# Two-layer graph attention with layer norm, masking and a gated residual

A Trainium2 kernel in raw Bass, and a series of changes to it. Each change is traced through the code, then its result is given.

The kernel takes graphs in pairs, and a full trip of `body` works on three of them: pair `i` (layer 0 and the layer-1 query and key projections), pair `b`, one older (the values and the first part of the layer-1 attention), and pair `c`, two older (the rest of the attention, the gate and the output). `pipeline` issues three trips straight, then a loop of two trips per turn, then three trips that drain. The sync queue moves data, the tensor engine multiplies into eight shared PSUM banks, and the scalar, vector and Pool engines do the exponentials, maxima, masks and sums. Buffers such as `M1`, `V`, `X1`, `QS` and `KS` exist twice and are picked by the parity of the pair, and `count` turns a pair into the semaphore value that a wait needs. Only semaphores order one engine against another; the Trainium skill (PSUM — Partial Sum Buffer) adds that matmuls complete in program order, that the scalar and vector queues are strict FIFO, and that an increment attached to an instruction fires on its completion.

## The inputs

The reference program's inputs, by name, type and shape:

~~~text
x: float32 [32, 256, 256]
adj: int32 [32, 256, 256]
L0_gnn_W: float32 [256, 256]
L0_gnn_a: float32 [512, 1]
L1_gnn_Wq: float32 [256, 256]
L1_gnn_Wk: float32 [256, 256]
L1_gnn_Wv: float32 [256, 256]
L1_gnn_Wg: float32 [256, 512]
L1_gnn_bg: float32 [256]
~~~

## The kernel

This version passes the check below. Parts that the changes do not touch are left out, as marked.

~~~python
import concourse.bass as bass
from concourse import mybir
from contextlib import ExitStack
def gnn_kernel(nc: bass.Bass, x, adj, w0, a0, wq, wk, wv, wg, bg, out):
    f32, f32r, bf16, i32 = mybir.dt.float32, mybir.dt.float32r, mybir.dt.bfloat16, mybir.dt.int32
    ALU = mybir.AluOpType
    ACT = mybir.ActivationFunctionType
    B, N, F = x.shape
    P = 128
    NH = 8
    DK = F // NH
    PAIRS = B // 2
    T = 2 * N // P
    NT = 2 * N
    FT = F // P
    HG = P // DK
    UN = 2 * NH
    NEG = -1e30
    BIG = 3e38
    SLOPE = 0.2
    EPS = 1e-5
    EMAX = 1e18
    SCALE = float(DK) ** -0.5
    KR = 3 * DK
    KM = KR + 2
    FIRST = 3
    PTS = 6
# ... lines 28 to 31 left out
    with ctx:
        def sb(name, shape, dt):
            return ctx.enter_context(nc.sbuf_tensor(name, shape, dt))
        def sem(name):
            return ctx.enter_context(nc.semaphore(name))
        def sems(name, n):
            return [sem(f"{name}{k}") for k in range(n)]
# ... lines 39 to 49 left out
        X = sb("X", [P, T, F], f32)
        ADJ = sb("ADJ", [P, T, N], i32)
        CL = sb("CL", [P, T, N], bf16)
        CLT = sb("CLT", [P, T, N], bf16)
        M1 = [sb(f"M1_{k}", [P, T, N], bf16) for k in range(2)]
        MN = [sb(f"MN_{k}", [P, T, N], bf16) for k in range(2)]
        XN = sb("XN", [P, T, F], f32)
        HTh, HTl = sb("HTh", [P, FT, NT], f32r), sb("HTl", [P, FT, NT], f32r)
        WH = sb("WH", [P, T, F + 2], f32)
        E0 = sb("E0", [P, T, N], f32)
        OUT = sb("OUT", [P, T, F], f32)
# ... lines 61 to 63 left out
        PRK = sb("PRK", [P, FT, NT], f32)
        QS = [sb(f"QS_{k}", [P, NH, NT], f32r) for k in range(2)]
        KS = [sb(f"KS_{k}", [P, NH, NT], f32r) for k in range(2)]
        V = [sb(f"V_{k}", [P, T, F], f32) for k in range(2)]
# ... lines 68 to 76 left out
        NM = sb("NM", [P, T, NH], f32)
        MH, ML = sb("MH", [NH, N], f32r), sb("ML", [NH, N], f32r)
        PT = [sb(f"PT{k}", [P, 2 * N], f32) for k in range(PTS)]
        RI = sb("RI", [P, FT, N], f32)
        C = sb("C", [P, FT, NT], f32)
        Ch, Cl = sb("Ch", [P, FT, NT], f32r), sb("Cl", [P, FT, NT], f32r)
        D = sb("D", [P, FT, NT], f32)
        G = sb("G", [P, FT, NT], f32)
        PR = [[WH[:, :, :].rearrange("p t f -> p (t f)")[:, 0:FT * NT].rearrange("p (f n) -> p f n", f=FT),
               E0[:, :, :].rearrange("p (f t) n -> p f (t n)", f=FT)],
              [PRK[:, :, :], G[:, :, :]]]
        def bank(name):
            return ctx.enter_context(nc.psum_tensor(name, [P, 512], f32))
        G0, G1, S0, S1, T0, T1, BC, BR = [bank(n) for n in ("G0", "G1", "S0", "S1", "T0", "T1", "BC", "BR")]
        SB, TB = [S0, S1], [T0, T1]
# ... lines 92 to 116 left out
        def count(pair, k=1, per=1):
            base, off = pair
            c = off * per + k
            if base is None:
                return c if off >= 0 else 0
            rows = base if per == 1 else base * per
            return rows + c if c else rows
        def of_unit(pair, u):
            return count(pair, u // 4 + 1, 4)
        held = [0]
        def hold(dve, pair):
            if pair[0] is not None:
                held[0] = (held[0] + 1) % 64
                dve.memset(tiny[:, held[0]:held[0] + 1], 0.0)
        def pipeline(eng, body):
            for n in range(FIRST):
                body((None, n), n % 2, n >= 0, n >= 1, n >= 2, True)
            with eng.Fori(FIRST, PAIRS - 2, 2) as i:
                for d in (0, 1):
                    body((i, d), (FIRST + d) % 2, True, True, True, True)
            for n in range(PAIRS - 1, PAIRS + 2):
                body((None, n), n % 2, n < PAIRS, n <= PAIRS, True, n + 1 < PAIRS)
        def following(pair):
            return pair[0], pair[1] + 1
        def prev(pair, n=1):
            return pair[0], pair[1] - n
        def pair_index(pair):
            base, off = pair
            return off if base is None else base + off if off else base
        block = ctx.enter_context(nc.Block())
        @block.sync
        def _(sp):
            stage = {"wq": XN[:, 0:2, :], "wk": XN[:, 2:4, :], "wv": E0[:, 0:2, :]}
            sp.dma_start(X[:, :, :], x_v[0]).then_inc(x_in, 16)
            sp.dma_start(ADJ[:, :, :], adj_v[0]).then_inc(adj_in, 16)
            sp.dma_start(WH[:, 0:2, 0:F], w0.rearrange("(f p) o -> p f o", p=P)).then_inc(a_in, 16)
            sp.dma_start(E0[:, 2:4, :], a0.rearrange("(j o) u -> u j o", j=2).broadcast_to([P, 2, F])).then_inc(a_in, 16)
            for name, w in (("wq", wq), ("wk", wk), ("wv", wv)):
                sp.dma_start(stage[name], w.rearrange("(f p) c -> p f c", p=P)).then_inc(w_in, 16)
# ... lines 156 to 158 left out
            def maximum_rows(a, pair, par):
                sp.wait_ge(m_hi, count(pair, a + 1, 2))
                sp.dma_start(QS[par][KR:KR + 1, :, a * N:(a + 1) * N].bitcast(f32), MH[:, :].bitcast(f32)).then_inc(max_in[a], 16)
                sp.wait_ge(m_lo, count(pair, a + 1, 2))
                sp.dma_start(QS[par][KR + 1:KR + 2, :, a * N:(a + 1) * N].bitcast(f32), ML[:, :].bitcast(f32)).then_inc(max_in[a], 16)
            def stack(n, pair, par, between=None):
                dst, rows = ((QS, (0, 0, 1)), (KS, (0, 1, 0)))[n]
                for part in (0, 1):
                    sp.wait_ge((qk_hi, qk_lo)[part], count(pair, 2 * n + 2, 4))
                    for j in range(3):
                        if rows[j] == part:
                            for g in range(HG):
                                if n == 0 and j == 1 and g == 0 and between is not None:
                                    maximum_rows(1, between, 1 - par)
                                sp.dma_start(dst[par][j * DK:(j + 1) * DK, g:NH:HG, :].bitcast(f32),
                                             PR[n][part][g * DK:(g + 1) * DK, :, :]).then_inc(stacked[n], 16)
            def body(i, par, A, Bs, Cs, more):
                b, c = prev(i), prev(i, 2)
                if A and more:
                    sp.wait_ge(adj_cut, count(i))
                    sp.wait_ge(mn_made, count(i))
                    sp.dma_start(ADJ[:, :, :], adj_v[pair_index(following(i))]).then_inc(adj_in, 16)
                if Bs:
                    maximum_rows(0, b, 1 - par)
                if Cs:
                    for h in range(2):
                        sp.wait_ge(fin, count(c, h + 1, 2))
                        sp.dma_start(out_v[pair_index(c)][:, 2 * h:2 * h + 2, :],
                                     OUT[:, 2 * h:2 * h + 2, :]).then_inc(out_done, 16)
                if A and more:
                    sp.wait_ge(x1_kept, count(i))
                    sp.wait_ge(ln_xn[1], count(i))
                    sp.dma_start(X[:, :, :], x_v[pair_index(following(i))]).then_inc(x_in, 16)
                if A:
                    stack(0, i, par, b if Bs else None)
                    stack(1, i, par)
                elif Bs:
                    maximum_rows(1, b, 1 - par)
# ... lines 197 to 199 left out
        def _(pool):
# ... lines 201 to 209 left out
            def over(column, n):
                return column.broadcast_to([P, T, n])
            def normalise(pair):
                pool.wait_ge(ln_rstd[0], count(pair))
                pool.wait_ge(h_t[3], count(prev(pair)))
                pool.tensor_tensor(XN[:, :, :], X[:, :, :], over(mv[:, :, 0:1], F), ALU.subtract).then_inc(xn_sub, 1)
                pool.wait_ge(xn_sub, count(pair))
                pool.tensor_tensor(XN[:, :, :], XN[:, :, :], over(rstd[:, :].rearrange("p (t u) -> p t u", u=1), F),
                                   ALU.mult).then_inc(ln_xn[0], 1)
            def c_low(a, pair):
                s = slice(a * N, (a + 1) * N)
                pool.wait_ge(c_hi, count(pair, a + 1, 2))
                pool.tensor_tensor(Cl[:, :, s], C[:, :, s], Ch[:, :, s].bitcast(f32), ALU.subtract).then_inc(c_lo, 1)
            def difference(a, pair, par):
                s = slice(a * N, (a + 1) * N)
                if a == 0:
                    pool.wait_ge(r_t, count(prev(pair), 2, 2))
                pool.tensor_tensor(D[:, :, s], H2h[par][:, :, s].bitcast(f32), C[:, :, s], ALU.subtract).then_inc(d_sub, 1)
                pool.wait_ge(d_sub, count(pair, a + 1, 2))
                pool.tensor_tensor(D[:, :, s], D[:, :, s], H2l[par][:, :, s].bitcast(f32), ALU.add).then_inc(d_made, 1)
            def body(i, par, A, Bs, Cs, more):
                b, c = prev(i), prev(i, 2)
                if Cs:
                    c_low(1, c)
                if A:
                    for a in range(2):
                        pool.wait_ge(e0_rinv, count(i, a + 1, 2))
                        pool.tensor_tensor(WH[:, 2 * a:2 * a + 2, 0:F], WH[:, 2 * a:2 * a + 2, 0:F],
                                           ri0[:, 2 * a:2 * a + 2].rearrange("p (t u) -> p t u", u=1).broadcast_to([P, 2, F]),
                                           ALU.mult).then_inc(wh_norm, 1)
                if Cs:
                    difference(1, c, par)
                if A:
                    for h in range(2):
                        pool.wait_ge(hp_x, count(i, h + 1, 2))
                        s = slice(2 * h, 2 * h + 2)
                        pool.tensor_tensor(X[:, s, :], X[:, s, :], XN[:, s, :], ALU.add).then_inc(x1_made, 1)
                    if more:
                        normalise(following(i))
                if Bs:
                    c_low(0, b)
                    difference(0, b, 1 - par)
# ... lines 252 to 254 left out
        def _(act):
# ... lines 256 to 264 left out
            act.wait_ge(wa_made, 4)
            act.activation(w0h[:, :, :], WH[:, 0:2, :], ACT.Copy).then_inc(w_hi, 1)
            act.wait_ge(bg_neg, 1)
            def inv_std(k, pair):
                act.wait_ge(ln_mv[k], count(pair))
                act.activation(rstd[:, :], mv[:, :, 1], ACT.Ln, bias=eps[:, 0:1]).then_inc(ln_log[k], 1)
                act.wait_ge(ln_log[k], count(pair))
                act.activation(rstd[:, :], rstd[:, :], ACT.Exp, scale=-0.5).then_inc(ln_rstd[k], 1)
            def relu_hi(layer, f, pair, dst):
                act.wait_ge(h_t[2 * layer + f], count(pair))
                act.activation(dst[:, f, :], (G0, G1)[f][:, :], ACT.Relu).then_inc(h_hi[2 * layer + f], 1)
            def exps(u, pair):
                act.wait_ge(st_mm[u % 4], of_unit(pair, u))
                if u >= PTS:
                    act.wait_ge(pv_mm, count(pair, (u - PTS) // 4 + 1, 4))
                else:
                    act.wait_ge(pv_mm, count(prev(pair), (max(w for w in range(UN) if w % PTS == u)) // 4 + 1, 4))
                act.activation(PT[u % PTS][:, :], TB[u % 2][:, :], ACT.Exp, scale=SCALE).then_inc(p_exp[u % 4], 1)
            def inv_sum(a, pair):
                act.wait_ge(pv_mm, count(pair, 2 * a + 2, 4))
                act.wait_ge(c_out, count(pair if a else prev(pair), 1 if a else 2, 2))
                act.activation(RI[:, :, :].rearrange("p f n -> p (f n)"), BR[:, :], ACT.Ln).then_inc(r_log, 1)
                act.wait_ge(r_log, count(pair, a + 1, 2))
                act.activation(RI[:, :, :], RI[:, :, :], ACT.Exp, scale=-1.0).then_inc(r_inv, 1)
            def c_high(a, pair):
                act.wait_ge(c_out, count(pair, a + 1, 2))
                act.activation(Ch[:, :, a * N:(a + 1) * N], C[:, :, a * N:(a + 1) * N], ACT.Copy).then_inc(c_hi, 1)
            def gate_exp(o, pair):
                act.wait_ge(z_mm, count(pair, o + 1, 2))
                act.activation(G[:, o, :], (BC, BR)[o][:, :], ACT.Exp, bias=nbg[:, o:o + 1], scale=-1.0).then_inc(z_exp, 1)
            def gate_log(o, pair):
                act.wait_ge(g_cut, count(pair, o + 1, 2))
                act.activation(G[:, o, :], G[:, o, :], ACT.Ln).then_inc(g_log, 1)
            def gate_inv(o, pair):
                act.wait_ge(g_log, count(pair, o + 1, 2))
                act.activation(G[:, o, :], G[:, o, :], ACT.Exp, scale=-1.0).then_inc(g_made, 1)
            def column_mask(t, pair):
                act.wait_ge(wh_out, count(pair, t + 1, 4))
                act.activation(E0[:, t, :], E0[:, t, :], ACT.Identity, bias=WH[:, t, F + 1:F + 2]).then_inc(e0_add, 1)
            def column_exps(a, pair):
                act.wait_ge(e0_leaky, count(pair, a + 1, 2))
                for t in (2 * a, 2 * a + 1):
                    last = act.activation(E0[:, t, :], E0[:, t, :], ACT.Exp, bias=ngm[:, t:t + 1], accum_out=rs0[:, t:t + 1])
                last.then_inc(e0_exp, 1)
            def value_out(n, pair, par):
                act.wait_ge(v_mm, count(pair, n + 1, 2))
                act.activation(V[par][:, 2 * n:2 * n + 2, :].rearrange("p t f -> p (t f)"), (G0, G1)[n][:, :], ACT.Copy).then_inc(v_out, 1)
            def qk_high(n, pair):
                act.wait_ge(qk_mm, count(pair, n + 1, 4))
                act.activation(PR[n // 2][0][:, n % 2, :].bitcast(f32r), (G0, G1)[n % 2][:, :], ACT.Copy).then_inc(qk_hi, 1)
            def product_out(t, pair):
                act.wait_ge(wh_mm, count(pair, t + 1, 4))
                if t == 0:
                    act.wait_ge(stacked[0], count(prev(pair), 192, 192))
                act.activation(WH[:, t, :], (G1, G0)[t % 2][:, 0:F + 2], ACT.Copy).then_inc(wh_out, 1)
            def body(i, par, A, Bs, Cs, more):
                b, c = prev(i), prev(i, 2)
                if Bs:
                    value_out(0, b, 1 - par)
                    value_out(1, b, 1 - par)
                for n in range(8):
                    if Cs:
                        exps(NH + n, c)
                    if A and n in (2, 3):
                        relu_hi(0, n - 2, i, HTh)
                    if A and n == 4:
                        act.wait_ge(adj_t, count(i))
                        act.wait_ge(m1_made, count(b))
                        act.activation(CLT[:, :, :].rearrange("p t n -> p (t n)"), G0[:, :].bitcast(bf16), ACT.Copy).then_inc(clt_made, 1)
                    if A and n > 4:
                        product_out(n - 5, i)
                if A:
                    act.wait_ge(m0_made, count(i))
                    for t in range(T - 1):
                        column_mask(t, i)
                if Cs:
                    inv_sum(1, c)
                if A:
                    product_out(3, i)
                    column_mask(3, i)
                if Cs:
                    c_high(1, c)
                if A:
                    column_exps(0, i)
                    column_exps(1, i)
                if Cs:
                    gate_exp(0, c)
                    gate_log(0, c)
# ... lines 353 to 358 left out
                        act.wait_ge(hp_mm, count(i, h + 1, 2))
                        act.activation(XN[:, 2 * h:2 * h + 2, :].rearrange("p t f -> p (t f)"), (G0, G1)[h][:, :], ACT.Relu,
                                       scale=1.0 - SLOPE).then_inc(hp_relu, 1)
                if Bs:
                    exps(0, b)
                    exps(1, b)
                if A:
                    inv_std(1, i)
                if Bs:
                    exps(2, b)
                    exps(3, b)
                if A:
                    act.wait_ge(ln_nmr, count(i))
                    for t in range(T):
                        last = act.activation(XN[:, t, :], X[:, t, :], ACT.Identity, bias=nmr[:, t:t + 1], scale=rstd[:, t:t + 1])
                    last.then_inc(ln_xn[1], 1)
                    relu_hi(1, 0, i, H2h[par])
                    relu_hi(1, 1, i, H2h[par])
                if Bs:
                    exps(4, b)
                    exps(5, b)
                for n in range(4):
                    if A:
                        qk_high(n, i)
                        if n == 2 and more:
                            inv_std(0, following(i))
                    if Bs:
                        if n < 2:
                            exps(6 + n, b)
                        elif n == 2:
                            inv_sum(0, b)
                        else:
                            c_high(0, b)
            inv_std(0, (None, 0))
            pipeline(act, body)
        @block.vector
        def _(dve):
            for k in range(2):
                last = dve.memset(KS[k][KR:KM, :, :].bitcast(f32), 1.0)
            last.then_inc(ks_ones, 1)
            dve.wait_ge(a_in, 48)
            for j in range(2):
                for f in range(FT):
                    dve.tensor_tensor_reduce(out=C[:, j, f * F:(f + 1) * F], in0=WH[:, f, 0:F], in1=E0[:, 2 + j, :], scale=1.0, scalar=0.0,
                                             op0=ALU.mult, op1=ALU.add, accum_out=WH[:, f, F + j:F + j + 1]).then_inc(wa_made, 1)
            dve.tensor_scalar(nbg[:, :], rstd[:, 0:2], -1.0, None, ALU.mult).then_inc(bg_neg, 1)
            for n, (ps, hi, lo) in enumerate(((S0, wqh, wql), (S1, wkh, wkl), (T0, wvh, wvl))):
                dve.wait_ge(w_hi, n + 1)
# ... lines 407 to 413 left out
            dve.wait_ge(wa_made, 4)
            dve.tensor_tensor(w0l[:, :, :], WH[:, 0:2, :], w0h[:, :, :].bitcast(f32), ALU.subtract).then_inc(w_lo, 1)
            dve.wait_ge(bg_neg, 1)
            def stats(k, src, pair, tiles):
                for t in tiles:
                    last = dve.bn_stats(bst[:, t, :], src[:, t, :])
                if t < T - 1:
                    return
                last.then_inc(ln_bst[k], 1)
                dve.wait_ge(ln_bst[k], count(pair))
                dve.wait_ge(ln_xn[1 - k], count(pair if k else prev(pair)))
                hold(dve, pair)
                for t in range(T):
                    last = dve.bn_aggr(mv[:, t, :], bst[:, t, :])
                last.then_inc(ln_mv[k], 1)
            def relu_lo(layer, pair, dst, hi):
                for f in range(FT):
                    dve.wait_ge(h_hi[2 * layer + f], count(pair))
                    dve.scalar_tensor_tensor(out=dst[:, f, :], in0=(G0, G1)[f][:, :], scalar=0.0, in1=hi[:, f, :].bitcast(f32),
                                             op0=ALU.max, op1=ALU.subtract).then_inc(h_lo[2 * layer + f], 1)
            def qk_low(n, pair):
                dve.wait_ge(qk_hi, count(pair, n + 1, 4))
                dve.tensor_tensor(PR[n // 2][1][:, n % 2, :].bitcast(f32r), (G0, G1)[n % 2][:, :],
                                  PR[n // 2][0][:, n % 2, :], ALU.subtract).then_inc(qk_lo, 1)
            def score_max(u, pair, par):
                a, h = u // NH, u % NH
                if u == 0:
                    dve.wait_ge(s_mm[u % 4], of_unit(pair, u))
                    dve.wait_ge(m_t, count(prev(pair), 2, 2))
                    hold(dve, pair)
                else:
                    dve.wait_ge(s_mm[u % 4], of_unit(pair, u))
                    hold(dve, pair)
                for t in range(2):
                    ps = SB[u % 2][:, t * N:(t + 1) * N]
                    last = dve.tensor_tensor_reduce(out=ps, in0=ps, in1=MN[par][:, 2 * a + t, :],
                                                    scale=-1.0, scalar=BIG, op0=ALU.add, op1=ALU.min,
                                                    accum_out=NM[:, 2 * a + t, h:h + 1])
                last.then_inc(s_max[u % 4], 1)
            def max_parts(a, pair, ps):
                dve.wait_ge(m_t, count(pair, a + 1, 2))
                dve.wait_ge(max_in[1 - a], count(pair if a else prev(pair), 32, 32))
                dve.tensor_copy(MH[:, :], ps[0:NH, 0:N]).then_inc(m_hi, 1)
                dve.wait_ge(m_hi, count(pair, a + 1, 2))
                dve.tensor_tensor(ML[:, :], ps[0:NH, 0:N], MH[:, :].bitcast(f32), ALU.subtract).then_inc(m_lo, 1)
            def attention_out(a, pair):
                dve.wait_ge(r_inv, count(pair, a + 1, 2))
                if a == 0:
                    dve.wait_ge(z_mm, count(prev(pair), 2, 2))
                    dve.wait_ge(r_made, count(prev(pair), 2, 2))
                    dve.wait_ge(c_lo, count(prev(pair), 2, 2))
                dve.tensor_tensor(C[:, :, a * N:(a + 1) * N], BC[:, :].rearrange("p (f n) -> p f n", f=FT), RI[:, :, :],
                                  ALU.mult).then_inc(c_out, 1)
            def gate_cut(o, pair):
                dve.wait_ge(z_exp, count(pair, o + 1, 2))
                dve.tensor_scalar(G[:, o, :], G[:, o, :], EMAX, 1.0, ALU.min, ALU.add).then_inc(g_cut, 1)
            def mix(o, pair):
                dve.wait_ge(d_made, count(pair, 2, 2))
                dve.wait_ge(g_made, count(pair, o + 1, 2))
                dve.tensor_tensor(D[:, o, :], D[:, o, :], G[:, o, :], ALU.mult).then_inc(gd_made, 1)
                dve.wait_ge(gd_made, count(pair, o + 1, 2))
                dve.tensor_tensor(D[:, o, :], D[:, o, :], C[:, o, :], ALU.add).then_inc(r_made, 1)
            def output(h, pair, par):
                dve.wait_ge(r_t, count(pair, h + 1, 2))
                if h == 0:
                    dve.wait_ge(out_done, count(prev(pair), 32, 32))
                dve.tensor_tensor(OUT[:, 2 * h:2 * h + 2, :].rearrange("p t f -> p (t f)"), (G0, G1)[h][:, :],
                                  X1[par][:, 2 * h:2 * h + 2, :].rearrange("p t f -> p (t f)"), ALU.add).then_inc(fin, 1)
            def residual(h, pair):
                dve.wait_ge(hp_relu, count(pair, h + 1, 2))
                at = X[:, 2 * h:2 * h + 2, :].rearrange("p t f -> p (t f)")
                dve.scalar_tensor_tensor(out=at, in0=(G0, G1)[h][:, :], scalar=SLOPE, in1=at,
                                         op0=ALU.mult, op1=ALU.add).then_inc(hp_x, 1)
            def column_inverse(a, pair):
                dve.wait_ge(e0_exp, count(pair, a + 1, 2))
                dve.reciprocal(ri0[:, 2 * a:2 * a + 2], rs0[:, 2 * a:2 * a + 2]).then_inc(e0_rinv, 1)
            def body(i, par, A, Bs, Cs, more):
                b, c = prev(i), prev(i, 2)
                bp = 1 - par
                if A:
# ... lines 494 to 496 left out
                    for u in range(UN - 4, UN):
                        dve.wait_ge(s_max[u % 4], of_unit(c, u))
                    dve.tensor_scalar(MN[par][:, :, :], ADJ[:, :, :], 0.0, NEG, ALU.is_equal, ALU.mult).then_inc(mn_made, 1)
                    relu_lo(0, i, HTl, HTh)
                    dve.wait_ge(clt_made, count(i))
                    dve.wait_ge(stacked[0], count(b, 192, 192))
                    dve.tensor_scalar(E0[:, :, :], CLT[:, :, :], 0.0, NEG, ALU.is_le, ALU.mult).then_inc(m0_made, 1)
                if Bs:
                    dve.wait_ge(mn_made, count(b))
                    score_max(0, b, bp)
                    score_max(1, b, bp)
                if Cs:
                    attention_out(1, c)
                if Bs:
                    score_max(2, b, bp)
                    score_max(3, b, bp)
                if A:
                    dve.wait_ge(sib_t, count(i))
                    dve.wait_ge(e0_add, count(i, 4, 4))
                    hold(dve, i)
                    for t in range(T):
                        a = t // 2
                        last = dve.tensor_tensor_reduce(out=E0[:, t, :], in0=G1[:, a * N:(a + 1) * N], in1=E0[:, t, :], scale=1.0,
                                                        scalar=-BIG, op0=ALU.add, op1=ALU.max, accum_out=mx0[:, t:t + 1])
                    last.then_inc(e0_max, 1)
                    dve.wait_ge(e0_max, count(i))
                    dve.tensor_scalar(nm0[:, :], mx0[:, :], -1.0, None, ALU.mult).then_inc(e0_nm, 1)
                    dve.wait_ge(e0_nm, count(i))
                    dve.scalar_tensor_tensor(out=ngm[:, :], in0=nm0[:, :], scalar=SLOPE, in1=nm0[:, :], op0=ALU.mult,
                                             op1=ALU.min).then_inc(e0_ngm, 1)
                    dve.wait_ge(e0_ngm, count(i))
                    for a in range(2):
                        e0 = E0[:, 2 * a:2 * a + 2, :].rearrange("p t n -> p (t n)")
                        dve.scalar_tensor_tensor(out=e0, in0=e0, scalar=SLOPE, in1=e0, op0=ALU.mult, op1=ALU.max).then_inc(e0_leaky, 1)
                if Bs:
                    score_max(4, b, bp)
                if A:
                    column_inverse(0, i)
                if Bs:
                    score_max(5, b, bp)
                if A:
                    column_inverse(1, i)
                if Cs:
                    gate_cut(0, c)
                if Bs:
                    score_max(6, b, bp)
                if Cs:
                    gate_cut(1, c)
                if Bs:
                    score_max(7, b, bp)
                    max_parts(0, b, S0)
                if A:
                    dve.tensor_scalar(M1[par][:, :, :], CLT[:, :, :], 0.0, NEG, ALU.is_equal, ALU.mult).then_inc(m1_made, 1)
                if A:
                    residual(0, i)
                if Cs:
                    mix(0, c)
                if A:
                    residual(1, i)
                if Cs:
                    mix(1, c)
                if Bs:
                    score_max(NH, b, bp)
                    score_max(NH + 1, b, bp)
                if A:
                    dve.wait_ge(x1_made, count(i, 1, 2))
                    stats(1, X, i, (0, 1))
                    dve.wait_ge(x1_made, count(i, 2, 2))
                    stats(1, X, i, (2, 3))
                if Bs:
                    score_max(NH + 2, b, bp)
                if A:
                    dve.wait_ge(ln_rstd[1], count(i))
                    dve.scalar_tensor_tensor(out=nmr[:, :], in0=mv[:, :, 0], scalar=-1.0, in1=rstd[:, :], op0=ALU.mult,
                                             op1=ALU.mult).then_inc(ln_nmr, 1)
                if Cs:
                    output(0, c, par)
                if Bs:
                    score_max(NH + 3, b, bp)
                if Cs:
                    output(1, c, par)
                if A:
                    dve.wait_ge(fin, count(c, 2, 2))
                    dve.tensor_copy(X1[par][:, :, :], X[:, :, :]).then_inc(x1_kept, 1)
                    relu_lo(1, i, H2l[par], H2h[par])
                if Bs:
                    score_max(NH + 4, b, bp)
                    score_max(NH + 5, b, bp)
                for n in range(4):
                    if A:
                        qk_low(n, i)
                    if Bs:
                        if n < 2:
                            score_max(NH + 6 + n, b, bp)
                        if n == 1:
                            max_parts(1, b, S0)
                        elif n == 2:
                            attention_out(0, b)
                    if n == 1 and more:
                        dve.wait_ge(x_in, count(following(i), 16, 16))
                        stats(0, X, following(i), range(T))
            dve.wait_ge(x_in, 16)
            stats(0, X, (None, 0), range(T))
            pipeline(dve, body)
        @block.tensor
        def _(pe):
            pe.wait_ge(c_made, 6)
            srcs = ((16, S0, XN[:, 0:2, :]), (32, S1, XN[:, 2:4, :]), (48, T0, E0[:, 0:2, :]),
                    (64, BC, G[:, :, 0:F]), (64, BR, G[:, :, F:2 * F]))
            pe.wait_ge(w_in, 64)
# ... lines 607 to 622 left out
            def feature_transposes(layer, f, ps):
                for t in range(T):
                    last = pe.transpose(ps[:, t * P:(t + 1) * P], XN[:, t, f * P:(f + 1) * P], ident[:, :])
                last.then_inc(h_t[2 * layer + f], 1)
            def scores(u, pair, par):
                a, h = u // NH, u % NH
                if u == 0:
                    for s in stacked:
                        pe.wait_ge(s, count(pair, 192, 192))
                if u % NH == 0:
                    pe.wait_ge(m_lo, count(pair if u else prev(pair), 1 if u else 2, 2))
                if u >= 2:
                    pe.wait_ge(s_max[(u - 2) % 4], of_unit(pair, u - 2))
                else:
                    pe.wait_ge(s_max[(UN + u - 2) % 4], of_unit(prev(pair), UN + u - 2))
                for t in range(2):
                    last = pe.matmul(SB[u % 2][:, t * N:(t + 1) * N], QS[par][0:KR, h, a * N + t * P:a * N + (t + 1) * P],
                                     KS[par][0:KR, h, a * N:(a + 1) * N], start=True, stop=True)
                last.then_inc(s_mm[u % 4], 1)
            def scores_t(u, pair, par):
                a, h = u // NH, u % NH
                if h == 0:
                    pe.wait_ge(max_in[a], count(pair, 32, 32))
                    pe.wait_ge(m1_made, count(pair))
                if u >= 2:
                    pe.wait_ge(p_exp[(u - 2) % 4], of_unit(pair, u - 2))
                else:
                    pe.wait_ge(p_exp[(UN + u - 2) % 4], of_unit(prev(pair), UN + u - 2))
                ps = TB[u % 2]
                pe.matmul(ps[:, :], identb[:, :], M1[par][:, 2 * a:2 * a + 2, :].rearrange("p t n -> p (t n)"),
                          start=True, stop=False)
                for t in range(2):
                    last = pe.matmul(ps[:, t * N:(t + 1) * N], KS[par][0:KM, h, a * N + t * P:a * N + (t + 1) * P],
                                     QS[par][0:KM, h, a * N:(a + 1) * N], start=False, stop=(t == 1))
                last.then_inc(st_mm[u % 4], 1)
            def weighted(g, pair, par):
                a, o = g // 2, g % 2
                if o == 0:
                    if a == 0:
                        pe.wait_ge(z_exp, count(prev(pair), 2, 2))
                    else:
                        pe.wait_ge(c_out, count(pair, 1, 2))
                for rhs_ones in (False, True):
                    ps = BR if rhs_ones else BC
                    for t in range(2):
                        for k in range(HG):
                            u = 4 * g + k
                            if t == 0 and not rhs_ones:
                                pe.wait_ge(p_exp[u % 4], of_unit(pair, u))
                            lhs = ones[:, :] if rhs_ones else V[par][:, 2 * a + t, o * P + k * DK:o * P + (k + 1) * DK]
                            last = pe.matmul(ps[k * DK:(k + 1) * DK, o * N:(o + 1) * N], lhs, PT[u % PTS][:, t * N:(t + 1) * N],
                                             start=(t == 0), stop=(t == 1))
                last.then_inc(pv_mm, 1)
            def max_transposes(a, pair):
                for u in range(NH * a + 4, NH * a + NH):
                    pe.wait_ge(s_max[u % 4], of_unit(pair, u))
                for t in range(2):
                    last = pe.transpose(S0[0:NH, t * P:(t + 1) * P], NM[:, 2 * a + t, :], ident[:, :])
                last.then_inc(m_t, 1)
            def gate(o, half, par, only=None):
                hi, lo = (H2h[par], H2l[par]) if half == "x" else (Ch, Cl)
                k = FT if half == "x" else 0
                return split((BC, BR)[o][:, :], [(wgh[:, f + k, o * P:(o + 1) * P], wgl[:, f + k, o * P:(o + 1) * P],
                                                  hi[:, f, :], lo[:, f, :]) for f in range(FT)],
                             half == "x", half == "c", only=only)
            def products(t, pair):
                s = slice(t * P, (t + 1) * P)
                split((G1, G0)[t % 2][:, 0:F + 2], [(HTh[:, f, s], HTl[:, f, s], w0h[:, f, :], w0l[:, f, :]) for f in range(FT)],
                      True, True).then_inc(wh_mm, 1)
            def values(n, pair, par):
                pe.wait_ge(qk_lo, count(pair, n + 3, 4))
                for t in (2 * n, 2 * n + 1):
                    s = slice(t * P, (t + 1) * P)
                    last = split((G0, G1)[n][:, (t % 2) * F:(t % 2 + 1) * F],
                                 [(H2h[par][:, f, s], H2l[par][:, f, s], wvh[:, f, :], wvl[:, f, :]) for f in range(FT)], True, True)
                last.then_inc(v_mm, 1)
# ... lines 699 to 711 left out
            def graph_sum(a, pair):
                pe.wait_ge(wh_norm, count(pair, a + 1, 2))
                for t in range(2):
                    for j in range(2):
                        last = pe.matmul((G0, G1)[a][:, t * F:(t + 1) * F], E0[:, 2 * a + j, t * P:(t + 1) * P],
                                         WH[:, 2 * a + j, 0:F], start=(j == 0), stop=(j == 1))
                last.then_inc(hp_mm, 1)
            def result_transposes(h):
                for t in (2 * h, 2 * h + 1):
                    for f in range(FT):
                        last = pe.transpose((G0, G1)[h][:, (t % 2) * F + f * P:(t % 2) * F + (f + 1) * P],
                                            D[:, f, t * P:(t + 1) * P], ident[:, :])
                last.then_inc(r_t, 1)
            def body(i, par, A, Bs, Cs, more):
                b, c = prev(i), prev(i, 2)
                bp = 1 - par
                if Bs:
                    values(0, b, bp)
                    values(1, b, bp)
                for n in range(8):
                    if Cs:
                        scores_t(NH + n, c, par)
                    if A and n in (2, 3):
                        if n == 2:
                            pe.wait_ge(ln_xn[0], count(i))
                        pe.wait_ge(v_out, count(b, n - 1, 2))
                        feature_transposes(0, n - 2, (G0, G1)[n - 2])
                    if Cs and n == 4:
                        weighted(2, c, par)
                    if A and n == 4:
# ... lines 742 to 748 left out
                    if A and n > 4:
                        t = n - 5
                        if t == 0:
                            pe.wait_ge(h_lo[1], count(i))
                        elif t == 1:
                            pe.wait_ge(clt_made, count(i))
                        else:
                            pe.wait_ge(wh_out, count(i, t - 1, 4))
                        products(t, i)
                if Bs:
                    scores(0, b, bp)
                    scores(1, b, bp)
                if Cs:
                    weighted(3, c, par)
                if Bs:
                    scores(2, b, bp)
                    scores(3, b, bp)
                if A:
                    pe.wait_ge(wh_out, count(i, 2, 4))
                    products(3, i)
                    for t in range(T):
                        pe.wait_ge(wh_out, count(i, max(t + 1, 3), 4))
                        last = pe.transpose(G1[:, t * P:(t + 1) * P], WH[:, t, F:F + 1].broadcast_to([P, P]), ident[:, :])
                    last.then_inc(sib_t, 1)
                if Cs:
                    pe.wait_ge(c_out, count(c, 2, 2))
                    gate(0, "x", par)
                    gate(1, "x", par)
                    pe.wait_ge(c_hi, count(c, 2, 2))
                    gate(0, "c", par, only=0)
                    pe.wait_ge(c_lo, count(c, 2, 2))
                    gate(0, "c", par, only=1).then_inc(z_mm, 1)
                if Bs:
                    scores(4, b, bp)
                    scores(5, b, bp)
                if Cs:
                    gate(1, "c", par).then_inc(z_mm, 1)
# ... lines 786 to 790 left out
                if Bs:
                    max_transposes(0, b)
                if A:
                    pe.wait_ge(e0_max, count(i))
                    graph_sum(1, i)
                if Bs:
                    for n in range(2):
                        scores_t(n, b, bp)
                        scores(NH + n, b, bp)
                if Cs:
                    pe.wait_ge(r_made, count(c, 2, 2))
                    for h in range(2):
                        if A:
                            pe.wait_ge(hp_x, count(i, h + 1, 2))
                        result_transposes(h)
                if Bs:
                    for n in range(2, 4):
                        scores_t(n, b, bp)
                        scores(NH + n, b, bp)
                    pe.wait_ge(v_out, count(b, 2, 2))
                    weighted(0, b, bp)
                if A:
                    pe.wait_ge(ln_xn[1], count(i))
                    for f in range(FT):
                        pe.wait_ge(hp_x, count(i, f + 1, 2))
                        pe.wait_ge(fin, count(c, f + 1, 2))
                        feature_transposes(1, f, (G0, G1)[f])
                if Bs:
# ... lines 819 to 821 left out
                for n in range(4):
# ... lines 823 to 825 left out
                    if A:
                        qk_product(n, i, par)
                    if Bs:
                        if n < 2:
                            scores_t(6 + n, b, bp)
                            scores(NH + 6 + n, b, bp)
                        if n == 1:
                            weighted(1, b, bp)
                            max_transposes(1, b)
            pipeline(pe, body)
_INS = ["x", "adj", "L0_gnn_W", "L0_gnn_a", "L1_gnn_Wq", "L1_gnn_Wk", "L1_gnn_Wv", "L1_gnn_Wg", "L1_gnn_bg"]
def kernel(**inputs):
    import numpy as _np
    import concourse.bacc as _bacc
    from concourse import mybir as _mybir
    from concourse.bass_utils import run_bass_kernel_spmd as _run
    nc = _bacc.Bacc("TRN2", target_bir_lowering=False, num_devices=1)
    arrays, args = {}, []
    for name in _INS:
        a = _np.ascontiguousarray(inputs[name])
        arrays[f"in_{name}"] = a
        args.append(nc.dram_tensor(f"in_{name}", a.shape, _mybir.dt.from_np(a.dtype), kind="ExternalInput").ap())
    shape = inputs["x"].shape
    args.append(nc.dram_tensor("out_dram", shape, _mybir.dt.from_np(_np.dtype("float32")), kind="ExternalOutput").ap())
    gnn_kernel(nc, *args)
    r = _run(nc, [arrays], core_ids=[0])
    return r.results[0]["out_dram"]
~~~

## The check

Each version is built for the chip and then run in the instruction-level simulator with its race detector on. The run must end, and the outputs must be finite and agree with the reference within bounds. A version can fail by a data race (a PSUM bank conflict among them), a semaphore race, a deadlock, NaN or inf, wrong values, a read of memory that it has not written, or a refusal by the build. The simulator fills memory that was never written with NaN and refuses most reads of bytes that still belong to an earlier tile.

## Change 1, to the kernel above

~~~diff
--- before.py
+++ after.py
@@ -368,6 +368,7 @@
                     exps(2, b)
                     exps(3, b)
                 if A:
+                    inv_std(1, i)
                     act.wait_ge(ln_nmr, count(i))
                     for t in range(T):
                         last = act.activation(XN[:, t, :], X[:, t, :], ACT.Identity, bias=nmr[:, t:t + 1], scale=rstd[:, t:t + 1])
@@ -380,15 +381,13 @@
                 for n in range(4):
                     if A:
                         qk_high(n, i)
-                        if n == 2 and more:
-                            inv_std(0, following(i))
-                    if Bs:
-                        if n < 2:
-                            exps(6 + n, b)
-                        elif n == 2:
-                            inv_sum(0, b)
-                        else:
-                            c_high(0, b)
+                    if Bs and n < 2:
+                        exps(6 + n, b)
+                    if n == 1 and more:
+                        inv_std(0, following(i))
+                if Bs:
+                    inv_sum(0, b)
+                    c_high(0, b)
             inv_std(0, (None, 0))
             pipeline(act, body)
         @block.vector
@@ -467,10 +466,11 @@
             def gate_cut(o, pair):
                 dve.wait_ge(z_exp, count(pair, o + 1, 2))
                 dve.tensor_scalar(G[:, o, :], G[:, o, :], EMAX, 1.0, ALU.min, ALU.add).then_inc(g_cut, 1)
-            def mix(o, pair):
+            def mix_product(o, pair):
                 dve.wait_ge(d_made, count(pair, 2, 2))
                 dve.wait_ge(g_made, count(pair, o + 1, 2))
                 dve.tensor_tensor(D[:, o, :], D[:, o, :], G[:, o, :], ALU.mult).then_inc(gd_made, 1)
+            def mix_sum(o, pair):
                 dve.wait_ge(gd_made, count(pair, o + 1, 2))
                 dve.tensor_tensor(D[:, o, :], D[:, o, :], C[:, o, :], ALU.add).then_inc(r_made, 1)
             def output(h, pair, par):
@@ -540,61 +540,69 @@
                     gate_cut(0, c)
                 if Bs:
                     score_max(6, b, bp)
-                if Cs:
-                    gate_cut(1, c)
-                if Bs:
                     score_max(7, b, bp)
                     max_parts(0, b, S0)
-                if A:
-                    dve.tensor_scalar(M1[par][:, :, :], CLT[:, :, :], 0.0, NEG, ALU.is_equal, ALU.mult).then_inc(m1_made, 1)
+                if Cs:
+                    gate_cut(1, c)
                 if A:
                     residual(0, i)
                 if Cs:
-                    mix(0, c)
+                    mix_product(0, c)
                 if A:
                     residual(1, i)
                 if Cs:
-                    mix(1, c)
-                if Bs:
-                    score_max(NH, b, bp)
-                    score_max(NH + 1, b, bp)
+                    mix_sum(0, c)
                 if A:
                     dve.wait_ge(x1_made, count(i, 1, 2))
                     stats(1, X, i, (0, 1))
+                if Bs:
+                    score_max(NH, b, bp)
+                if A:
                     dve.wait_ge(x1_made, count(i, 2, 2))
                     stats(1, X, i, (2, 3))
-                if Bs:
-                    score_max(NH + 2, b, bp)
+                if Cs:
+                    mix_product(1, c)
                 if A:
                     dve.wait_ge(ln_rstd[1], count(i))
                     dve.scalar_tensor_tensor(out=nmr[:, :], in0=mv[:, :, 0], scalar=-1.0, in1=rstd[:, :], op0=ALU.mult,
                                              op1=ALU.mult).then_inc(ln_nmr, 1)
                 if Cs:
+                    mix_sum(1, c)
+                if Bs:
+                    score_max(NH + 1, b, bp)
+                    score_max(NH + 2, b, bp)
+                if Cs:
                     output(0, c, par)
+                    output(1, c, par)
                 if Bs:
                     score_max(NH + 3, b, bp)
-                if Cs:
-                    output(1, c, par)
                 if A:
                     dve.wait_ge(fin, count(c, 2, 2))
                     dve.tensor_copy(X1[par][:, :, :], X[:, :, :]).then_inc(x1_kept, 1)
+                    dve.tensor_scalar(M1[par][:, :, :], CLT[:, :, :], 0.0, NEG, ALU.is_equal, ALU.mult).then_inc(m1_made, 1)
                     relu_lo(1, i, H2l[par], H2h[par])
                 if Bs:
                     score_max(NH + 4, b, bp)
                     score_max(NH + 5, b, bp)
-                for n in range(4):
-                    if A:
-                        qk_low(n, i)
-                    if Bs:
-                        if n < 2:
-                            score_max(NH + 6 + n, b, bp)
-                        if n == 1:
-                            max_parts(1, b, S0)
-                        elif n == 2:
-                            attention_out(0, b)
-                    if n == 1 and more:
-                        dve.wait_ge(x_in, count(following(i), 16, 16))
-                        stats(0, X, following(i), range(T))
+                if more:
+                    dve.wait_ge(x_in, count(following(i), 16, 16))
+                    stats(0, X, following(i), (0, 1))
+                if A:
+                    qk_low(0, i)
+                if Bs:
+                    score_max(NH + 6, b, bp)
+                if more:
+                    stats(0, X, following(i), (2, 3))
+                if A:
+                    qk_low(1, i)
+                if Bs:
+                    score_max(NH + 7, b, bp)
+                    max_parts(1, b, S0)
+                if A:
+                    qk_low(2, i)
+                    qk_low(3, i)
+                if Bs:
+                    attention_out(0, b)
             dve.wait_ge(x_in, 16)
             stats(0, X, (None, 0), range(T))
             pipeline(dve, body)
@@ -794,9 +802,13 @@
                     pe.wait_ge(e0_max, count(i))
                     graph_sum(1, i)
                 if Bs:
-                    for n in range(2):
-                        scores_t(n, b, bp)
-                        scores(NH + n, b, bp)
+                    scores(NH, b, bp)
+                    scores(NH + 1, b, bp)
+                    scores_t(0, b, bp)
+                    scores_t(1, b, bp)
+                    scores(NH + 2, b, bp)
+                    scores_t(2, b, bp)
+                    scores_t(3, b, bp)
                 if Cs:
                     pe.wait_ge(r_made, count(c, 2, 2))
                     for h in range(2):
@@ -804,9 +816,7 @@
                             pe.wait_ge(hp_x, count(i, h + 1, 2))
                         result_transposes(h)
                 if Bs:
-                    for n in range(2, 4):
-                        scores_t(n, b, bp)
-                        scores(NH + n, b, bp)
+                    scores(NH + 3, b, bp)
                     pe.wait_ge(v_out, count(b, 2, 2))
                     weighted(0, b, bp)
                 if A:
~~~

The change adds a call of `inv_std(1, i)` after `exps(3, b)`, splits `mix` into `mix_product` and `mix_sum`, moves the `M1` write, and reorders the layer-1 score work on three engines. Two things are to be checked: whether each wait on `ln_log[1]` and `ln_rstd[1]` stands for the `rstd` write its reader needs, and whether the new order of `scores`, `scores_t` and `result_transposes` closes no wait cycle.

The scalar engine's `body` now calls `inv_std(1, i)` twice for a pair: after `exps(1, b)` and again after `exps(3, b)`. Each call issues a Ln into `rstd` behind a wait on `ln_mv[1]`, then an Exp over `rstd` behind a wait on `ln_log[1]`. In trip 0 `Bs` is false, so no `exps` stands between the calls. The first Ln brings `ln_log[1]` to 1, and the first Exp writes `rstd`. The second Ln waits for `ln_mv[1]` at 1, which already holds, and writes `rstd` again. No scalar line between them waits on `ln_rstd[1]`, so these two writes are unordered, which is a data race.

The reader is exposed as well: `dve.wait_ge(ln_rstd[1], count(i))` passes at 1, after the first Exp, so `nmr` can read the second call's logarithm.

The score order closes no circle. `scores_t(3, b)` is issued before the wait on `r_made`, and `scores(NH + 2, b)` needs only the maximum of unit 8, which the vector engine takes before its `ln_rstd[1]` wait.

Verdict: it fails with a data race.

Result: the version failed with a data race.

~~~text
RaceCondition: Single-core race (core 0)
WRITE(rstd) without proper synchronization with prior op WRITE(rstd) which is Activation instruction #27, but this WRITE is only synchronized with Activation instructions through #26.
Prior Instruction I-637 : ACT Activation wait:S[ln_log1]>=1 out=[dt.float32@rstd_set:[[4, 128], [1, 4]]] in=[dt.float32@rstd_set:[[4, 128], [1, 4]], 0, -0.5, 0] func=ActivationFunctionType.Exp  update:S[ln_rstd1]++1
Current Instruction I-639 : ACT Activation wait:S[ln_mv1]>=1 out=[dt.float32@rstd_set:[[4, 128], [1, 4]]] in=[dt.float32@mv_set+1:[[8, 128], [2, 4]], dt.float32@eps_set:[[1, 128], [1, 1]], 1, 0] func=ActivationFunctionType.Ln  update:S[ln_log1]++1
~~~

## Change 2, to the kernel above

~~~diff
--- before.py
+++ after.py
@@ -298,9 +298,6 @@
             def gate_inv(o, pair):
                 act.wait_ge(g_log, count(pair, o + 1, 2))
                 act.activation(G[:, o, :], G[:, o, :], ACT.Exp, scale=-1.0).then_inc(g_made, 1)
-            def column_mask(t, pair):
-                act.wait_ge(wh_out, count(pair, t + 1, 4))
-                act.activation(E0[:, t, :], E0[:, t, :], ACT.Identity, bias=WH[:, t, F + 1:F + 2]).then_inc(e0_add, 1)
             def column_exps(a, pair):
                 act.wait_ge(e0_leaky, count(pair, a + 1, 2))
                 for t in (2 * a, 2 * a + 1):
@@ -319,12 +316,11 @@
                 act.activation(WH[:, t, :], (G1, G0)[t % 2][:, 0:F + 2], ACT.Copy).then_inc(wh_out, 1)
             def body(i, par, A, Bs, Cs, more):
                 b, c = prev(i), prev(i, 2)
-                if Bs:
-                    value_out(0, b, 1 - par)
-                    value_out(1, b, 1 - par)
                 for n in range(8):
                     if Cs:
                         exps(NH + n, c)
+                    if Bs and n < 2:
+                        value_out(n, b, 1 - par)
                     if A and n in (2, 3):
                         relu_hi(0, n - 2, i, HTh)
                     if A and n == 4:
@@ -333,15 +329,15 @@
                         act.activation(CLT[:, :, :].rearrange("p t n -> p (t n)"), G0[:, :].bitcast(bf16), ACT.Copy).then_inc(clt_made, 1)
                     if A and n > 4:
                         product_out(n - 5, i)
-                if A:
+                if Cs:
+                    inv_sum(1, c)
+                if A:
+                    product_out(3, i)
                     act.wait_ge(m0_made, count(i))
-                    for t in range(T - 1):
-                        column_mask(t, i)
-                if Cs:
-                    inv_sum(1, c)
-                if A:
-                    product_out(3, i)
-                    column_mask(3, i)
+                    act.wait_ge(wh_out, count(i, 4, 4))
+                    for t in range(T):
+                        last = act.activation(E0[:, t, :], E0[:, t, :], ACT.Identity, bias=WH[:, t, F + 1:F + 2])
+                    last.then_inc(e0_add, 1)
                 if Cs:
                     c_high(1, c)
                 if A:
@@ -501,18 +497,12 @@
                     dve.wait_ge(clt_made, count(i))
                     dve.wait_ge(stacked[0], count(b, 192, 192))
                     dve.tensor_scalar(E0[:, :, :], CLT[:, :, :], 0.0, NEG, ALU.is_le, ALU.mult).then_inc(m0_made, 1)
-                if Bs:
-                    dve.wait_ge(mn_made, count(b))
-                    score_max(0, b, bp)
-                    score_max(1, b, bp)
                 if Cs:
                     attention_out(1, c)
-                if Bs:
-                    score_max(2, b, bp)
-                    score_max(3, b, bp)
-                if A:
+                if A:
+                    dve.tensor_scalar(M1[par][:, :, :], CLT[:, :, :], 0.0, NEG, ALU.is_equal, ALU.mult).then_inc(m1_made, 1)
                     dve.wait_ge(sib_t, count(i))
-                    dve.wait_ge(e0_add, count(i, 4, 4))
+                    dve.wait_ge(e0_add, count(i))
                     hold(dve, i)
                     for t in range(T):
                         a = t // 2
@@ -529,13 +519,18 @@
                         e0 = E0[:, 2 * a:2 * a + 2, :].rearrange("p t n -> p (t n)")
                         dve.scalar_tensor_tensor(out=e0, in0=e0, scalar=SLOPE, in1=e0, op0=ALU.mult, op1=ALU.max).then_inc(e0_leaky, 1)
                 if Bs:
-                    score_max(4, b, bp)
+                    dve.wait_ge(mn_made, count(b))
+                    score_max(0, b, bp)
                 if A:
                     column_inverse(0, i)
                 if Bs:
-                    score_max(5, b, bp)
+                    score_max(1, b, bp)
+                    score_max(2, b, bp)
                 if A:
                     column_inverse(1, i)
+                if Bs:
+                    for u in range(3, 6):
+                        score_max(u, b, bp)
                 if Cs:
                     gate_cut(0, c)
                 if Bs:
@@ -725,12 +720,11 @@
             def body(i, par, A, Bs, Cs, more):
                 b, c = prev(i), prev(i, 2)
                 bp = 1 - par
-                if Bs:
-                    values(0, b, bp)
-                    values(1, b, bp)
                 for n in range(8):
                     if Cs:
                         scores_t(NH + n, c, par)
+                    if Bs and n < 2:
+                        values(n, b, bp)
                     if A and n in (2, 3):
                         if n == 2:
                             pe.wait_ge(ln_xn[0], count(i))
@@ -755,14 +749,8 @@
                         else:
                             pe.wait_ge(wh_out, count(i, t - 1, 4))
                         products(t, i)
-                if Bs:
-                    scores(0, b, bp)
-                    scores(1, b, bp)
                 if Cs:
                     weighted(3, c, par)
-                if Bs:
-                    scores(2, b, bp)
-                    scores(3, b, bp)
                 if A:
                     pe.wait_ge(wh_out, count(i, 2, 4))
                     products(3, i)
@@ -770,10 +758,17 @@
                         pe.wait_ge(wh_out, count(i, max(t + 1, 3), 4))
                         last = pe.transpose(G1[:, t * P:(t + 1) * P], WH[:, t, F:F + 1].broadcast_to([P, P]), ident[:, :])
                     last.then_inc(sib_t, 1)
+                if Bs:
+                    scores(0, b, bp)
+                    scores(1, b, bp)
                 if Cs:
                     pe.wait_ge(c_out, count(c, 2, 2))
                     gate(0, "x", par)
                     gate(1, "x", par)
+                if Bs:
+                    scores(2, b, bp)
+                    scores(3, b, bp)
+                if Cs:
                     pe.wait_ge(c_hi, count(c, 2, 2))
                     gate(0, "c", par, only=0)
                     pe.wait_ge(c_lo, count(c, 2, 2))
@@ -829,9 +824,9 @@
                         if n < 2:
                             scores_t(6 + n, b, bp)
                             scores(NH + 6 + n, b, bp)
-                        if n == 1:
+                        elif n == 2:
+                            max_transposes(1, b)
                             weighted(1, b, bp)
-                            max_transposes(1, b)
             pipeline(pe, body)
 _INS = ["x", "adj", "L0_gnn_W", "L0_gnn_a", "L1_gnn_Wq", "L1_gnn_Wk", "L1_gnn_Wv", "L1_gnn_Wg", "L1_gnn_bg"]
 def kernel(**inputs):
~~~

The change moves `values`, `value_out` and the first `scores` later, adds an earlier `M1` write, merges the four `e0_add` increments into one, and puts `max_transposes(1, b)` after `qk_product(2)`. Two things are to be checked: whether every `M1` write is ordered against the `scores_t` reads and the `CLT` rewrite that `m1_made` guards, and whether `max_parts(1, b)` can get `m_t` without a wait cycle.

`M1[par]` is now written twice per pair, so `m1_made` reaches 2(b + 1) while its waits ask for b + 1; other lines must order the writes. The new write stands behind `attention_out(1, c)`, whose `r_inv` follows `pv_mm` at 4c + 4 from `weighted(3, c)`, issued after every `scores_t` of pair c. The wait on `e0_max` separates the two writes. Both precede `qk_low(2, b)` in the strict FIFO vector queue, and `values(0, b)` waits for `qk_lo` at 4b + 3 before any `scores_t` of pair b. Both also precede `stats(0, ...)`, and the scalar engine waits on its `ln_mv[0]` in `inv_std(0, following(i))` before the next `CLT` rewrite. Reads and rewrite are ordered.

`max_parts(1, b)` waits for `m_t` at 2b + 2, which now comes after `qk_product(2)`. `qk_high` shows that product 2 lands in G0, whose readers are `qk_high(0)` and `qk_low(0)`. `qk_low(0)` waits for `qk_high(0)` and is issued before `max_parts(1, b)`, as is `score_max(NH + 7, b, bp)`, the last maximum that `max_transposes(1, b)` needs. No cycle closes.

Verdict: it passes the check.

Result: the version passed the check.

## Change 3, on top of change 2

~~~diff
--- before.py
+++ after.py
@@ -298,6 +298,9 @@
             def gate_inv(o, pair):
                 act.wait_ge(g_log, count(pair, o + 1, 2))
                 act.activation(G[:, o, :], G[:, o, :], ACT.Exp, scale=-1.0).then_inc(g_made, 1)
+            def column_mask(t, pair):
+                act.wait_ge(wh_out, count(pair, t + 1, 4))
+                act.activation(E0[:, t, :], E0[:, t, :], ACT.Identity, bias=WH[:, t, F + 1:F + 2]).then_inc(e0_add, 1)
             def column_exps(a, pair):
                 act.wait_ge(e0_leaky, count(pair, a + 1, 2))
                 for t in (2 * a, 2 * a + 1):
@@ -316,6 +319,9 @@
                 act.activation(WH[:, t, :], (G1, G0)[t % 2][:, 0:F + 2], ACT.Copy).then_inc(wh_out, 1)
             def body(i, par, A, Bs, Cs, more):
                 b, c = prev(i), prev(i, 2)
+                if Bs:
+                    value_out(0, b, 1 - par)
+                    value_out(1, b, 1 - par)
                 for n in range(8):
                     if Cs:
                         exps(NH + n, c)
@@ -541,8 +547,6 @@
                     score_max(7, b, bp)
                     max_parts(0, b, S0)
                 if A:
-                    dve.tensor_scalar(M1[par][:, :, :], CLT[:, :, :], 0.0, NEG, ALU.is_equal, ALU.mult).then_inc(m1_made, 1)
-                if A:
                     residual(0, i)
                 if Cs:
                     mix(0, c)
@@ -571,7 +575,6 @@
                 if Cs:
                     output(1, c, par)
                 if A:
-                    dve.wait_ge(fin, count(c, 2, 2))
                     dve.tensor_copy(X1[par][:, :, :], X[:, :, :]).then_inc(x1_kept, 1)
                     relu_lo(1, i, H2l[par], H2h[par])
                 if Bs:
@@ -583,9 +586,8 @@
                     if Bs:
                         if n < 2:
                             score_max(NH + 6 + n, b, bp)
-                        if n == 1:
+                        elif n == 2:
                             max_parts(1, b, S0)
-                        elif n == 2:
                             attention_out(0, b)
                     if n == 1 and more:
                         dve.wait_ge(x_in, count(following(i), 16, 16))
~~~

The change adds two `value_out` calls at the start of the scalar engine's body, drops the later `M1` write and the `fin` wait before the `X1` copy, and moves `max_parts(1, b)` after `qk_low(2, i)`. Two things are to be checked: whether each `v_out` wait covers every read of `G0` and `G1` by `value_out`, and whether `output` has finished reading `X1[par]` before the copy overwrites it.

`value_out` now runs four times for pair b: twice at the head of the scalar engine's `body`, then again in the loop at n = 0 and n = 1. Each call waits only on `v_mm`, copies G0 or G1 into `V` and increments `v_out`. In trip 1 `Cs` is false, so no `exps` stands between. The third call writes `V[0][:, 0:2, :]`, which the first call wrote. Its wait, `v_mm` at 1, already holds, and no scalar line between them waits on `v_out`. The two writes are unordered, a data race.

The chip is exposed too. `pe.wait_ge(v_out, count(b, n - 1, 2))` asks for 1 and 2, which the first two calls supply, so `feature_transposes` may overwrite G0 while the third call has still to read it.

`output(0, c, par)` and `output(1, c, par)` read `X1[par]`, and the copy that overwrites it follows with the `fin` wait gone, so no wait orders that pair either. It needs `Cs`, first true in trip 2, so the `V` race is met first.

Verdict: it fails with a data race.

Result: the version failed with a data race.

~~~text
RaceCondition: Single-core race (core 0)
WRITE(V_0) without proper synchronization with prior op WRITE(V_0) which is Activation instruction #40, but this WRITE is only synchronized with Activation instructions through #39.
Prior Instruction I-657 : ACT Activation wait:S[v_mm]>=1 out=[dt.float32@V_0_set:[[1024, 128], [1, 512]]] in=[dt.float32@G0_set:[[512, 128], [1, 512]], 0, 1, 0] func=ActivationFunctionType.Copy  update:S[v_out]++1
Current Instruction I-661 : ACT Activation wait:S[v_mm]>=1 out=[dt.float32@V_0_set:[[1024, 128], [1, 512]]] in=[dt.float32@G0_set:[[512, 128], [1, 512]], 0, 1, 0] func=ActivationFunctionType.Copy  update:S[v_out]++1
~~~
